# A change to a kernel

A Trainium2 kernel in Tile. Each change is traced through the code before it is run; then its result is given, and at the end why.

## The inputs

From the reference program:

~~~python
kernel_name = 'mk_cond_resid_d4_seqx_r4_9d0153'
~~~

The reference program's inputs, by name, type and shape:

~~~text
x: float32 [32, 64, 1024]
itok_B_78_3631: int32 [32]
itok_B_0_15: int32 [32]
itok_B_1_14: int32 [32]
itok_B_2_6: int32 [32]
L0_cond_log_dt: float32 [64]
L0_cond_C: float32 [64, 64, 2]
L0_cond_log_A_real: float32 [64, 64]
L0_cond_A_imag: float32 [64, 64]
L0_cond_D: float32 [64]
L1_cond_weight: float32 [16, 1024, 1024]
L2_cond_weight: float32 [16, 1024, 1024]
L3_cond_W_gate: float32 [2752, 1024]
L3_cond_W_up: float32 [2752, 1024]
L3_cond_W_down: float32 [1024, 2752]
L3_cond_A_gate: float32 [1, 16, 16, 1024]
L3_cond_B_gate: float32 [1, 16, 2752, 16]
L3_cond_A_up: float32 [1, 16, 16, 1024]
L3_cond_B_up: float32 [1, 16, 2752, 16]
L3_cond_A_down: float32 [1, 16, 16, 2752]
L3_cond_B_down: float32 [1, 16, 1024, 16]
~~~

## The kernel

This version passes the check below.

~~~python
import math
from contextlib import ExitStack
import concourse.bass as bass
import concourse.tile as tile
from concourse import mybir
from concourse._compat import with_exitstack
F32 = mybir.dt.float32
I32 = mybir.dt.int32
AF = mybir.ActivationFunctionType
ALU = mybir.AluOpType
SP = mybir.EngineType.SP
ACT = mybir.EngineType.Activation
P = 128
B, H, L = 32, 64, 1024
NS = 64
KT = L // P
NCK = 4
BC = B // NCK
TC = BC * H
F = 2752
FH = F // 2
FM = (FH + P - 1) // P
BLOCKS = ((0, 6), (6, FM))
MB = 6
SEG = 3
TH = TC // 2
KH = KT // 2
R = 16
NE = 16
NOTHER = BC * KT + BC // 2 + 1
AT_GATED, AT_DOWN = 4, 5
HG = 16
LQ = 32
KROW = P + L
TWO_PI = 2.0 * math.pi
MAGIC = 1.5 * 2.0**23
C1 = 6.28125
C2 = float(int((TWO_PI - C1) * 2.0**20) / 2.0**20)
C3 = TWO_PI - C1 - C2
LN2_HI = 0.693359375
LN2_LO = math.log(2.0) - LN2_HI
PI_IN = 3.1415925
CO_LVAL = 0
CO_PHI = CO_LVAL + 2 * LQ
CO_SGN = CO_PHI + 4
CO_POS = CO_SGN + 1
CO_R = CO_POS + KT
CO_OFF = CO_R + 1
CO_ID = CO_OFF + FM
CO_BM = CO_ID + P
CO_N = CO_BM + TC
@with_exitstack
def kernel_body(
    ctx: ExitStack,
    tc: tile.TileContext,
    consts: bass.AP,
    xt: bass.AP,
    xf: bass.AP,
    ssm: bass.AP,
    lens: bass.AP,
    ids: bass.AP,
    ids_lora: bass.AP,
    w1: bass.AP,
    w2: bass.AP,
    wg: bass.AP,
    wu: bass.AP,
    wd: bass.AP,
    ag: bass.AP,
    au: bass.AP,
    ad: bass.AP,
    bgu: bass.AP,
    bd: bass.AP,
    out: bass.AP,
):
    nc = tc.nc
    cpool = ctx.enter_context(tc.tile_pool(name="cpool", bufs=1))
    xpool = ctx.enter_context(tc.tile_pool(name="xpool", bufs=2))
    wpool = ctx.enter_context(tc.tile_pool(name="wpool", bufs=9))
    psum = ctx.enter_context(
        tc.tile_pool(name="psum", bufs=6, space=bass.MemoryType.PSUM)
    )
    dpool = ctx.enter_context(
        tc.tile_pool(name="dpool", bufs=1, space=bass.MemoryType.DRAM)
    )
    def ps_tile(name):
        return psum.tile([P, 512], F32, tag="ps", name=name)
    def acc_tile(name):
        return psum.tile([P, 512], F32, tag="acc", name=name, bufs=2)
    cst = cpool.tile([P, CO_N], F32, tag="cst", name="cst")
    nc.sync.dma_start(cst, consts)
    ident = cst[:, CO_ID : CO_ID + P]
    bmask = cst[:, CO_BM : CO_BM + TC]
    ids_sb = cpool.tile([1, 3 * B], I32, tag="ids", name="ids_sb")
    nc.sync.dma_start(ids_sb, ids)
    il = cpool.tile([P, NCK], I32, tag="il", name="il")
    nc.sync.dma_start(il, ids_lora)
    rowf = cpool.tile([P, NCK], F32, tag="rowf", name="rowf")
    nc.vector.tensor_scalar(
        rowf, il, float(R), cst[:, CO_R : CO_R + 1], ALU.mult, ALU.add
    )
    rows = cpool.tile([P, NCK, FM], I32, tag="rows", name="rows")
    for c in range(NCK):
        nc.vector.tensor_scalar(
            rows[:, c, :],
            cst[:, CO_OFF : CO_OFF + FM],
            rowf[:, c : c + 1],
            None,
            ALU.add,
        )
    def x_tile(pool, c, tag):
        return pool.tile([P, KT, TC], F32, tag=tag, name=f"x{c}")
    xs = [x_tile(xpool, c, "x") for c in range(2)]
    parked = []
    with tc.tile_pool(name="x2pool", bufs=1) as x2pool:
        late = [x_tile(x2pool, c, f"x{c}") for c in range(2, NCK)]
        convolution(tc, cst, xt, xf, ssm, lens, xs + late, ps_tile)
        for c, x_c in enumerate(late, 2):
            d = dpool.tile([P, KT, TC], F32, tag=f"xd{c}", name=f"xd{c}")
            nc.scalar.dma_start(d, x_c)
            parked.append(d)
    loads = []
    ypool = ctx.enter_context(tc.tile_pool(name="ypool", bufs=2))
    def adapter(w, layer, b0, done):
        c, lo = b0 // BC, (b0 % BC) * H
        es = []
        for b in (b0, b0 + 1):
            with ExitStack() as after:
                if len(loads) > 1:
                    after.enter_context(tc.issue_after(loads[-2]))
                es.append(
                    nc.values_load(
                        ids_sb[0:1, layer * B + b : layer * B + b + 1],
                        engines=[SP],
                        min_val=0,
                        max_val=NE - 1,
                    )
                )
        acc = [acc_tile(f"pa{layer}_{b0}_{i}") for i in range(2)]
        for kt in range(KT):
            if kt:
                yield
            wts = []
            for s, e in enumerate(es):
                wt = wpool.tile([P, L], F32, tag="w", name=f"wa{layer}_{b0 + s}_{kt}")
                load = nc.sync.dma_start(
                    wt, w[bass.ds(e, 1), kt].rearrange("e p f -> p (e f)")
                )
                wts.append(wt)
            for i in range(2):
                for s in range(2):
                    nc.tensor.matmul(
                        acc[i][s * H : (s + 1) * H, :],
                        xs[c][:, kt, lo + s * H : lo + (s + 1) * H],
                        wts[s][:, i * 512 : (i + 1) * 512],
                        start=(kt == 0),
                        stop=(kt == KT - 1),
                    )
        loads.append(load.ins)
        y = ypool.tile([P, L], F32, tag="y", name=f"y{layer}_{b0}")
        for i in range(2):
            nc.scalar.copy(y[:, i * 512 : (i + 1) * 512], acc[i])
        yield
        done.append((c, lo, y, f"{layer}_{b0}"))
    def residual(c, lo, y, name):
        for q in range(0, KT, 4):
            ps = ps_tile(f"py{name}_{q}").rearrange("p (k t) -> p k t", t=P)
            for i in range(4):
                nc.tensor.transpose(
                    ps[:, i, :], y[:, (q + i) * P : (q + i + 1) * P], ident
                )
            cols = xs[c][:, q : q + 4, lo : lo + P]
            nc.vector.tensor_add(cols, ps, cols)
    def adapters(c):
        first, second = [], []
        for i in range(BC // 2 + 1):
            if i < BC // 2:
                yield from adapter(w1, 0, c * BC + 2 * i, first)
            if i > 0:
                yield from adapter(w2, 1, c * BC + 2 * i - 2, second)
                if i < BC // 2:
                    residual(*first[i])
                residual(*second[i - 1])
                yield
            else:
                residual(*first[0])
                yield
    hpool = ctx.enter_context(tc.tile_pool(name="hpool", bufs=1))
    gpool = ctx.enter_context(tc.tile_pool(name="gpool", bufs=2))
    apool = ctx.enter_context(tc.tile_pool(name="apool", bufs=MB))
    def gather(table, c, piece, width, tag, name, bufs):
        t = gpool.tile([P, width], F32, tag=tag, name=name, bufs=bufs)
        nc.gpsimd.indirect_dma_start(
            out=t,
            out_offset=None,
            in_=table,
            in_offset=bass.IndirectOffsetOnAxis(
                ap=rows[:, c, piece : piece + 1], axis=0
            ),
        )
        return t
    cols = []
    def columns(table, c, n, name):
        raw = gpool.tile([P, BC, n, R], F32, tag="raw", name=f"raw_{name}", bufs=1)
        for b in range(BC):
            with ExitStack() as after:
                if len(cols) > 3:
                    after.enter_context(tc.issue_after(cols[-4]))
                e = nc.values_load(
                    ids_sb[0:1, 2 * B + c * BC + b : 2 * B + c * BC + b + 1],
                    engines=[ACT],
                    min_val=0,
                    max_val=NE - 1,
                )
            load = nc.scalar.dma_start(
                raw[:, b], table[bass.ds(e, 1)].rearrange("e p n r -> (e p) n r")
            )
            cols.append(load.ins)
        t = gpool.tile([P, n, BC, R], F32, tag="at", name=f"at_{name}", bufs=1)
        nc.scalar.copy(t, raw.rearrange("p b n r -> p n b r"))
        return t.rearrange("p n b r -> p n (b r)")
    FIRST, SECOND, BOTH = range(3)
    tms = {}
    for name in "gud":
        t = hpool.tile([P, 3, TH], F32, tag=f"tm_{name}", name=f"tm_{name}")
        nc.vector.memset(t, 0.0)
        tms[name] = t
    def low_rank(at, n, x_of, t, name, more=False):
        ps = ps_tile(f"pl_{name}")
        for i in range(n):
            x_i, k = x_of(i)
            for j in range(BC // 2):
                nc.tensor.matmul(
                    ps[2 * R * j : 2 * R * (j + 1), : 2 * H],
                    at[:k, i, 2 * R * j : 2 * R * (j + 1)],
                    x_i[:, 2 * H * j : 2 * H * (j + 1)],
                    start=(i == 0),
                    stop=(i == n - 1),
                )
        for j in range(BC // 2):
            r = slice(2 * R * j, 2 * R * (j + 1))
            half = j * 2 // (BC // 2)
            at_ = slice(2 * H * (j % 2), 2 * H * (j % 2 + 1))
            mask = bmask[r, 2 * H * j : 2 * H * (j + 1)]
            if more:
                v = gpool.tile([P, 2 * H], F32, tag="tv", name=f"tv_{name}_{j}")
                nc.vector.tensor_mul(v[r], ps[r, : 2 * H], mask)
                nc.vector.tensor_add(t[r, half, at_], t[r, half, at_], v[r])
            else:
                nc.vector.tensor_mul(t[r, half, at_], ps[r, : 2 * H], mask)
        q = slice(0, P // 2), slice(P // 2, P)
        nc.vector.tensor_copy(t[q[0], BOTH], t[q[0], FIRST])
        nc.vector.tensor_scalar(t[q[1], BOTH], t[q[1], SECOND], -1.0, None, ALU.mult)
    def stationary(w, n, name):
        s = gpool.tile([P, 3, KH, P], F32, tag="s", name=f"s_{name}")
        a11, a12, a21, a22 = (w[i][:, k, :n, :] for i in (0, 1) for k in (0, 1))
        s1, s2, s4 = (s[:, i, :n, :] for i in range(3))
        nc.vector.tensor_add(s1, a21, a22)
        nc.vector.tensor_sub(s2, s1, a11)
        nc.vector.tensor_sub(a21, a11, a21)
        nc.vector.tensor_sub(s4, a12, s2)
        return a11, a12, s4, a22, s1, s2, a21
    def moving(b11, b12, b21, b22, t1, t2, t3, t4):
        nc.vector.tensor_sub(t3, b22, b12)
        nc.vector.tensor_sub(t1, b12, b11)
        nc.vector.tensor_sub(t2, b22, t1)
        nc.vector.tensor_sub(t4, b21, t2)
        return b11, b21, b22, t4, t1, t2, t3
    def gated(c, m, xb, between):
        n = min(P, FH - m * P)
        bt = gather(bgu, c, m, 4 * P, "bgu", f"bgu_{c}_{m}", 2)
        bt = bt.rearrange("p (g i f) -> p g i f", g=2, i=2)
        cs = []
        for g, w in enumerate((wg, wu)):
            name = f"{c}_{m}_{g}"
            wt = []
            for i in (0, 1):
                t = wpool.tile([P, 2, KH, P], F32, tag="w", name=f"wf{i}_{name}")
                nc.sync.dma_start(t.rearrange("p k s f -> p (k s f)"), w[i, m])
                wt.append(t)
            ws = stationary(wt, KH, name)
            tm = tms["gu"[g]]
            def product(ps, j, start, lora=None):
                for kt in range(KH):
                    nc.tensor.matmul(
                        ps,
                        ws[j][:, kt, :n],
                        xb[j][:, kt, :],
                        start=start and kt == 0,
                        stop=lora is None and kt == KH - 1,
                        skip_group_check=True,
                    )
                if lora is not None:
                    i, tokens = lora
                    nc.tensor.matmul(
                        ps,
                        bt[:, g, i, :n],
                        tm[:, tokens],
                        start=False,
                        stop=True,
                        skip_group_check=True,
                    )
            pa, pb = (ps_tile(f"pf{i}_{name}") for i in range(2))
            (p1, p6), (p7, p5) = ((ps[:n, :TH], ps[:n, TH:]) for ps in (pa, pb))
            cq = gpool.tile([P, 4, TH], F32, tag=f"c{g}", name=f"c_{name}", bufs=1)
            u = gpool.tile([P, TH], F32, tag="u", name=f"u_{name}")
            product(p1, 0, True)
            nc.scalar.copy(u[:n], p1)
            product(p6, 5, False)
            nc.vector.tensor_add(u[:n], p6, u[:n])
            product(p7, 6, True, (1, SECOND))
            nc.vector.tensor_add(cq[:n, 3], p7, u[:n])
            product(p5, 4, False)
            nc.vector.tensor_add(cq[:n, 3], p5, cq[:n, 3])
            product(p1, 1, False, (0, FIRST))
            nc.scalar.copy(cq[:n, 0], p1)
            product(p5, 2, False, (0, SECOND))
            nc.vector.tensor_add(cq[:n, 1], p5, u[:n])
            product(p7, 3, False, (1, BOTH))
            nc.vector.tensor_add(cq[:n, 2], p7, u[:n])
            cs.append(cq)
            between(2 * m + g)
        act = apool.tile([P, 2, TC], F32, tag="act", name=f"act_{c}_{m}")
        a = act[:n].rearrange("p i (t n) -> p (i t) n", t=2)
        nc.scalar.activation(a, cs[0][:n], AF.Sigmoid)
        nc.vector.tensor_mul(a, a, cs[0][:n])
        nc.vector.tensor_mul(a, a, cs[1][:n])
        return act
    def ffn(c, others):
        pieces = [0, 0]
        def other(share, of=2 * FM * AT_GATED + 2 * KH * AT_DOWN):
            pieces[0] += share * NOTHER
            while pieces[1] * of < pieces[0]:
                next(others, None)
                pieces[1] += 1
        def between(i):
            if i == 0 and c and c + 1 < NCK:
                x_n = x_tile(xpool, c + 1, "x")
                nc.sync.dma_start(x_n, parked[c - 1])
                xs.append(x_n)
            other(AT_GATED if i else 0)
        x_c = xs[c]
        for name, table in (("g", ag), ("u", au)):
            at = columns(table, c, KT, f"{name}_{c}")
            low_rank(at, KT, lambda i: (x_c[:, i, :], P), tms[name], f"{name}_{c}")
        xq = [
            x_c[:, k * KH : (k + 1) * KH, t * TH : (t + 1) * TH]
            for k in (0, 1)
            for t in (0, 1)
        ]
        xd = hpool.tile([P, 7, KH, TH], F32, tag="xd", name=f"xd_{c}")
        for i, q in enumerate((0, 2, 3)):
            nc.scalar.copy(xd[:, 4 + i], xq[q])
        xb = moving(*xq, *(xd[:, i] for i in range(4)))
        xb = (xd[:, 4], xd[:, 5], xd[:, 6], *xb[3:])
        for block, (m0, m1) in enumerate(BLOCKS):
            nm = m1 - m0
            at = columns(ad[:, block, :, : 2 * nm], c, 2 * nm, f"d{block}_{c}")
            acts = []
            for m in range(m0, m1):
                acts.append(gated(c, m, xb, between))
            def k_of(m):
                return min(P, FH - m * P)
            def act_of(i):
                k = k_of(m0 + i % nm)
                return acts[i % nm][:k, i // nm], k
            td = tms["d"]
            low_rank(at, 2 * nm, act_of, td, f"d{block}_{c}", more=block > 0)
            last = m1 == FM
            if last:
                bt = gather(bd, c, 0, L, "bd", f"bd_{c}", 1)
            ab = []
            for i, act in enumerate(acts):
                k = k_of(m0 + i)
                t3 = apool.tile([P, 3, TH], F32, tag="actd", name=f"actd_{c}_{m0 + i}")
                q = [act[:k, h, t * TH : (t + 1) * TH] for h in (0, 1) for t in (0, 1)]
                ab.append(moving(*q, q[1], *(t3[:k, j] for j in range(3))))
            for h in range(KH):
                name = f"{c}_{block}_{h}"
                banks = [ps_tile(f"po{j}_{name}") for j in range(4)]
                home = {0: 0, 5: 1, 6: 2, 4: 3, 1: 4, 2: 5, 3: 6}
                pss = [banks[home[j] // 2][:, home[j] % 2 * TH :][:, :TH] for j in range(7)]
                for s0 in range(m0, m1, SEG):
                    nt = min(SEG, m1 - s0)
                    wt = []
                    for i in (0, 1):
                        t = wpool.tile([P, 2, KH, P], F32, tag="w", name=f"wd{i}_{name}_{s0}")
                        nc.sync.dma_start(t[:, :, :nt], wd[i, h, :, :, s0 : s0 + nt])
                        wt.append(t)
                    ws = stationary(wt, nt, f"{name}_{s0}")
                    for j in (0, 5, 6, 4, 1, 2, 3):
                        lora = {1: (0, FIRST), 2: (0, SECOND), 3: (1, BOTH), 6: (1, SECOND)}
                        lora = lora.get(j) if last and s0 + nt == m1 else None
                        for i in range(nt):
                            m = s0 + i
                            k = k_of(m)
                            nc.tensor.matmul(
                                pss[j],
                                ws[j][:k, i, :],
                                ab[m - m0][j],
                                start=(m == m0 and home[j] % 2 == 0),
                                stop=(m == m1 - 1 and lora is None),
                                skip_group_check=True,
                            )
                        if lora is not None:
                            i, tokens = lora
                            o = (h + i * KH) * P
                            nc.tensor.matmul(
                                pss[j],
                                bt[:, o : o + P],
                                td[:, tokens],
                                start=False,
                                stop=True,
                                skip_group_check=True,
                            )
                u = gpool.tile([P, 3, TH], F32, tag="uo", name=f"uo_{name}", bufs=1)
                p1, p2, p3, p4, p5, p6, p7 = pss
                x11, x12, x21, x22 = (
                    x_c[:, h + i * KH, t * TH : (t + 1) * TH] for i in (0, 1) for t in (0, 1)
                )
                u1, u2, u3 = (u[:, i] for i in range(3))
                nc.scalar.copy(u1, p1)
                nc.vector.tensor_add(u2, p6, u1)
                nc.vector.tensor_add(u3, p7, u2)
                nc.vector.tensor_add(x22, p5, x22)
                nc.vector.tensor_add(x12, p5, x12)
                nc.vector.tensor_add(x22, x22, u3)
                nc.vector.tensor_add(x12, x12, u2)
                nc.vector.tensor_add(x11, p2, x11)
                nc.vector.tensor_add(x11, x11, u1)
                nc.vector.tensor_add(x12, p3, x12)
                nc.vector.tensor_add(x21, p4, x21)
                nc.vector.tensor_add(x21, x21, u3)
                if last:
                    for i in (0, 1):
                        ht = h + i * KH
                        nc.scalar.dma_start(out[c, ht], x_c[:, ht, :])
                other(AT_DOWN)
    for _ in adapters(0):
        pass
    for c in range(NCK):
        others = adapters(c + 1) if c + 1 < NCK else iter(())
        ffn(c, others)
        for _ in others:
            pass
def convolution(tc, cst, xt, xf, ssm, lens, xs, ps_tile):
    nc = tc.nc
    with ExitStack() as ctx:
        s1 = ctx.enter_context(tc.tile_pool(name="s1", bufs=1))
        s2 = ctx.enter_context(tc.tile_pool(name="s2", bufs=2))
        s3 = ctx.enter_context(tc.tile_pool(name="s3", bufs=3))
        dram = ctx.enter_context(
            tc.tile_pool(name="kdram", bufs=1, space=bass.MemoryType.DRAM)
        )
        par = s1.tile([P, 6, H], F32, tag="par", name="par")
        nc.sync.dma_start(par, ssm)
        ln = s1.tile([P, B], I32, tag="len", name="ln")
        nc.sync.dma_start(ln, lens.partition_broadcast(P))
        aim, cre, cim, dskip = (par[:, i, :] for i in range(2, 6))
        n_small = [0]
        def small():
            n_small[0] += 1
            return s1.tile([P, H], F32, tag=f"sm{n_small[0]}", name=f"sm{n_small[0]}")
        def col(i):
            return cst[:, i : i + 1]
        def tt(o, a, b, op):
            nc.vector.tensor_tensor(o, a, b, op)
            return o
        def sine(theta, phi, turns, new):
            k, r = new("k"), new("r")
            nc.vector.tensor_scalar(k, theta, 1.0 / TWO_PI, turns, ALU.mult, ALU.add)
            nc.vector.tensor_scalar(k, k, MAGIC, MAGIC, ALU.add, ALU.subtract)
            nc.vector.scalar_tensor_tensor(r, k, -C1, theta, ALU.mult, ALU.add)
            nc.vector.scalar_tensor_tensor(r, k, -C2, r, ALU.mult, ALU.add)
            nc.vector.scalar_tensor_tensor(r, k, -C3, r, ALU.mult, ALU.add)
            nc.vector.tensor_scalar(r, r, phi, PI_IN, ALU.add, ALU.min)
            nc.vector.tensor_scalar(r, r, -PI_IN, None, ALU.max)
            s = new("s")
            nc.scalar.activation(s, r, AF.Sin)
            return s
        def exponential(v):
            n = v.shape[1]
            def new(name, dtype=F32):
                return s1.tile([P, n], dtype, tag=f"ex{name}", name=f"ex{name}")
            k, r, q, e = new("k"), new("r"), new("q"), new("e", I32)
            nc.vector.tensor_scalar(k, v, 1.0 / math.log(2.0), MAGIC, ALU.mult, ALU.add)
            nc.vector.tensor_scalar(k, k, MAGIC, -126.0, ALU.subtract, ALU.max)
            nc.vector.tensor_scalar(k, k, 127.0, None, ALU.min)
            nc.vector.scalar_tensor_tensor(r, k, -LN2_HI, v, ALU.mult, ALU.add)
            nc.vector.scalar_tensor_tensor(r, k, -LN2_LO, r, ALU.mult, ALU.add)
            nc.vector.tensor_scalar(q, r, 1.0 / math.factorial(8), None, ALU.mult)
            for i in range(7, 0, -1):
                nc.vector.scalar_tensor_tensor(
                    q, q, 1.0 / math.factorial(i), r, ALU.add, ALU.mult
                )
            nc.vector.tensor_scalar(e, k, 127.0, None, ALU.add)
            nc.vector.tensor_scalar(e, e, 23, None, ALU.logical_shift_left)
            nc.vector.scalar_tensor_tensor(
                k, q, 1.0, e.bitcast(F32), ALU.add, ALU.mult
            )
            return k
        x, y = small(), small()
        ex = exponential(par[:, 0:2, :].rearrange("p i h -> p (i h)"))
        dt, ea = ex[:, :H], ex[:, H:]
        nc.vector.scalar_tensor_tensor(x, ea, -1.0, dt, ALU.mult, ALU.mult)
        tt(y, aim, dt, ALU.mult)
        t, em, ep = small(), small(), small()
        nc.scalar.activation(t, x, AF.Tanh, scale=0.5)
        nc.vector.tensor_scalar(em, t, -1.0, 1.0, ALU.mult, ALU.add)
        nc.vector.reciprocal(em, em)
        nc.vector.scalar_tensor_tensor(em, t, 2.0, em, ALU.mult, ALU.mult)
        nc.vector.tensor_scalar(ep, em, 1.0, None, ALU.add)
        yh = small()
        nc.vector.tensor_scalar(yh, y, 0.5, None, ALU.mult)
        sh = sine(yh, 0.0, 0.0, lambda _: small())
        ch = sine(yh, math.pi / 2, 0.25, lambda _: small())
        zr, zi, u = small(), small(), small()
        nc.vector.scalar_tensor_tensor(u, ep, 2.0, sh, ALU.mult, ALU.mult)
        tt(zi, u, ch, ALU.mult)
        tt(u, u, sh, ALU.mult)
        tt(zr, em, u, ALU.subtract)
        nr, ni, v = small(), small(), small()
        tt(nr, zr, cre, ALU.mult)
        tt(v, zi, cim, ALU.mult)
        tt(nr, nr, v, ALU.subtract)
        tt(ni, zr, cim, ALU.mult)
        tt(v, zi, cre, ALU.mult)
        tt(ni, ni, v, ALU.add)
        den, w, ctr, cti = small(), small(), small(), small()
        tt(den, ea, ea, ALU.mult)
        tt(w, aim, aim, ALU.mult)
        tt(den, den, w, ALU.add)
        nc.vector.reciprocal(den, den)
        nc.vector.tensor_scalar(den, den, col(CO_SGN), None, ALU.mult)
        tt(ctr, ni, aim, ALU.mult)
        tt(w, nr, ea, ALU.mult)
        tt(ctr, ctr, w, ALU.subtract)
        tt(ctr, ctr, den, ALU.mult)
        tt(cti, ni, ea, ALU.mult)
        tt(w, nr, aim, ALU.mult)
        nc.vector.scalar_tensor_tensor(cti, cti, -1.0, w, ALU.mult, ALU.subtract)
        tt(cti, cti, den, ALU.mult)
        lnf = s1.tile([P, B], F32, tag="lnf", name="lnf")
        nc.vector.tensor_copy(lnf, ln)
        mask = s1.tile([P, KT, B], F32, tag="mask", name="mask")
        for kt in range(KT):
            nc.vector.tensor_scalar(
                mask[:, kt, :], lnf, col(CO_POS + kt), None, ALU.is_gt
            )
        maskf = mask.rearrange("p k b -> p (k b)")
        for c in range(NCK):
            nc.scalar.dma_start(xs[c], xt[:, c])
        zero = s1.tile([HG, P], F32, tag="zero", name="zero")
        nc.vector.memset(zero, 0.0)
        def kernels(g):
            h0 = g * HG
            shape = [P, HG, LQ]
            def over_l(ap):
                return ap[:, h0 : h0 + HG].unsqueeze(2).to_broadcast(shape)
            def over_h(at):
                return cst[:, at : at + LQ].unsqueeze(1).to_broadcast(shape)
            n = [0]
            def big(tag):
                n[0] += 1
                return s1.tile(shape, F32, tag=f"b{tag}", name=f"b{tag}{g}_{n[0]}")
            def powers(at, tag):
                theta, rho = big(f"th{tag}"), big(f"rho{tag}")
                tt(theta, over_l(y), over_h(at), ALU.mult)
                tt(rho, over_l(x), over_h(at), ALU.mult)
                nc.scalar.activation(rho, rho, AF.Exp)
                return theta, rho
            th1, rho1 = powers(CO_LVAL, "1")
            th2, rho2 = powers(CO_LVAL + LQ, "2")
            def flat_sine(theta, i, tag):
                return sine(
                    theta.rearrange("p h l -> p (h l)"),
                    col(CO_PHI + i),
                    col(CO_PHI + 2 + i),
                    lambda q: big(q if q == "k" else f"{q}{tag}").rearrange("p h l -> p (h l)"),
                ).rearrange("p (h l) -> p h l", l=LQ)
            p1 = flat_sine(th1, 0, "p")
            q1 = flat_sine(th1, 1, "q")
            p2 = flat_sine(th2, 0, "e")
            gt = s2.tile(shape, F32, tag="gt", name=f"gt{g}")
            et = s2.tile(shape, F32, tag="et", name=f"et{g}")
            tt(et, p2, rho2, ALU.mult)
            tt(p1, p1, over_l(ctr), ALU.mult)
            tt(q1, q1, over_l(cti), ALU.mult)
            tt(p1, p1, q1, ALU.add)
            tt(gt, p1, rho1, ALU.mult)
            ps = ps_tile(f"pk{g}")
            for i in range(HG):
                nc.tensor.matmul(
                    ps[:LQ, i * LQ : (i + 1) * LQ],
                    gt[:, i, :],
                    et[:, i, :],
                    start=True,
                    stop=True,
                )
            ks = s2.tile([LQ, HG, LQ], F32, tag="ks", name=f"ks{g}")
            nc.vector.tensor_copy(ks.rearrange("a h b -> a (h b)"), ps[:LQ, : HG * LQ])
            k0 = ks[0:1, :, 0]
            tt(k0, k0, dskip[0:1, h0 : h0 + HG], ALU.add)
            kp = dram.tile([HG, KROW], F32, tag=f"kp{g}", name=f"kp{g}")
            nc.scalar.dma_start(kp[:, :P], zero)
            nc.scalar.dma_start(kp[:, P:].rearrange("h (a b) -> a h b", b=LQ), ks)
            return kp
        def convolve(g, kp):
            for h0 in range(0, HG, 4):
                ha = g * HG + h0
                uf = s3.tile([P, 4, KT, B], F32, tag="uf", name=f"uf{ha}")
                nc.sync.dma_start(uf, xf[:, ha : ha + 4])
                tmp = s2.tile([P, 4, KT * B], F32, tag="tmp", name=f"tmp{ha}")
                for i in range(0, 4, 2):
                    hk = s3.tile([P, 2, L], F32, tag="hk", name=f"hk{ha + i}")
                    nc.sync.dma_start(
                        hk,
                        bass.AP(
                            tensor=kp.tensor,
                            offset=kp[h0 + i : h0 + i + 1, 1:2].offset,
                            ap=[[1, P], [KROW, 2], [1, L]],
                        ),
                    )
                    ps = ps_tile(f"pc{ha + i}").rearrange("p (i t) -> p i t", i=2)
                    for j in range(2):
                        for d in range(KT):
                            nc.tensor.matmul(
                                ps[:, j, d * B :],
                                hk[:, j, d * P : (d + 1) * P],
                                uf[:, i + j, : KT - d, :].rearrange("p k b -> p (k b)"),
                                start=(d == 0),
                                stop=(d == KT - 1),
                            )
                    tt(
                        tmp[:, i : i + 2, :],
                        ps,
                        maskf.unsqueeze(1).to_broadcast([P, 2, KT * B]),
                        ALU.mult,
                    )
                tv = tmp.rearrange("p i (k b) -> p k b i", b=B)
                for c in range(NCK):
                    xv = xs[c].rearrange("p k (b h) -> p k b h", h=H)[
                        :, :, :, ha : ha + 4
                    ]
                    tt(xv, xv, tv[:, :, c * BC : (c + 1) * BC, :], ALU.add)
        ready = kernels(0)
        for g in range(H // HG):
            nxt = kernels(g + 1) if g + 1 < H // HG else None
            convolve(g, ready)
            ready = nxt
def _constants(np):
    p = np.arange(P)
    im = p >= NS
    c = np.zeros((P, CO_N), np.float32)
    c[:, CO_LVAL : CO_LVAL + LQ] = LQ * np.arange(LQ)
    c[:, CO_LVAL + LQ : CO_LVAL + 2 * LQ] = np.arange(LQ)
    for i, turns in enumerate((np.where(im, 0.0, 0.25), np.where(im, 0.25, 0.5))):
        c[:, CO_PHI + i] = TWO_PI * turns
        c[:, CO_PHI + 2 + i] = turns
    c[:, CO_SGN] = np.where(im, -2.0, 2.0)
    c[:, CO_POS : CO_POS + KT] = p[:, None] + P * np.arange(KT)
    c[:, CO_R] = p % R
    c[:, CO_OFF : CO_OFF + FM] = NE * R * np.arange(FM)
    c[:, CO_ID : CO_ID + P] = np.eye(P)
    c[:, CO_BM : CO_BM + TC] = 0.5 * (p[:, None] // R == np.arange(TC) // H)
    return c
def _layouts(np, v):
    cont = np.ascontiguousarray
    def pad(a, axis, size):
        width = [(0, 0)] * a.ndim
        width[axis] = (0, size - a.shape[axis])
        return np.pad(a, width)
    x = v["x"]
    xt = x.reshape(NCK, TC, KT, P).transpose(3, 0, 2, 1)
    xf = x.reshape(B, H, KT, P)[..., ::-1].transpose(3, 1, 2, 0)
    def states(a):
        return np.concatenate([a.T, a.T])
    c = v["L0_cond_C"]
    ssm = np.stack(
        [
            np.broadcast_to(v["L0_cond_log_dt"], (P, H)),
            states(v["L0_cond_log_A_real"]),
            states(v["L0_cond_A_imag"]),
            states(c[..., 0]),
            states(c[..., 1]),
            np.broadcast_to(v["L0_cond_D"], (P, H)),
        ],
        axis=1,
    )
    def adapters(w):
        return w.transpose(0, 2, 1).reshape(NE, KT, P, L)
    def halves(w, axis):
        w = np.moveaxis(w, axis, 0).reshape(2, FH, -1)
        return pad(w, 1, FM * P).reshape(2, FM, P, -1)
    def hidden(w):
        w = halves(w, 0).reshape(2, FM, P, KT, P)
        return w.transpose(0, 1, 4, 3, 2).reshape(2, FM, P, L)
    wd = halves(v["L3_cond_W_down"], 1).reshape(2, FM, P, 2, KH, P)
    wd = wd.transpose(3, 4, 2, 0, 1, 5)
    def a_columns(a):
        return a[0].reshape(NE, R, KT, P).transpose(0, 3, 2, 1)
    ag, au = a_columns(v["L3_cond_A_gate"]), a_columns(v["L3_cond_A_up"])
    a = halves(v["L3_cond_A_down"][0].reshape(NE * R, F), 1)
    a = a.reshape(2, FM, P, NE, R).transpose(3, 2, 0, 1, 4)
    ad = np.zeros((NE, len(BLOCKS), P, 2 * MB, R), np.float32)
    for i, (m0, m1) in enumerate(BLOCKS):
        ad[:, i, :, : 2 * (m1 - m0)] = a[:, :, :, m0:m1].reshape(NE, P, -1, R)
    def b_rows(b):
        b = halves(b[0].transpose(1, 0, 2).reshape(F, NE * R), 0)
        return b.transpose(1, 3, 0, 2).reshape(FM, NE * R, 2 * P)
    bgu = np.stack([b_rows(v["L3_cond_B_gate"]), b_rows(v["L3_cond_B_up"])], axis=2)
    bd = v["L3_cond_B_down"][0].transpose(0, 2, 1).reshape(NE * R, L)
    ids = np.stack([v["itok_B_0_15"], v["itok_B_1_14"], v["itok_B_2_6"]])
    ids = ids.reshape(1, 3 * B)
    lora = np.repeat(v["itok_B_2_6"].reshape(NCK, BC), R, axis=1).T
    arrays = {
        "consts": _constants(np),
        "xt": xt,
        "xf": xf,
        "ssm": ssm,
        "lens": v["itok_B_78_3631"],
        "ids": ids,
        "ids_lora": lora,
        "w1": adapters(v["L1_cond_weight"]),
        "w2": adapters(v["L2_cond_weight"]),
        "wg": hidden(v["L3_cond_W_gate"]),
        "wu": hidden(v["L3_cond_W_up"]),
        "wd": wd,
        "ag": ag,
        "au": au,
        "ad": ad,
        "bgu": bgu.reshape(FM * NE * R, 4 * P),
        "bd": bd,
    }
    return {k: cont(a) for k, a in arrays.items()}
def kernel(**inputs):
    import numpy as np
    import concourse.bacc as bacc
    from concourse.bass_utils import run_bass_kernel_spmd
    arrays = _layouts(np, {k: np.asarray(a) for k, a in inputs.items()})
    nc = bacc.Bacc("TRN2", target_bir_lowering=False, num_devices=1)
    args = [
        nc.dram_tensor(
            f"in_{k}", a.shape, mybir.dt.from_np(a.dtype), kind="ExternalInput"
        ).ap()
        for k, a in arrays.items()
    ]
    out = nc.dram_tensor("out_y", (NCK, KT, P, TC), F32, kind="ExternalOutput").ap()
    with tile.TileContext(nc) as tc:
        kernel_body(tc, *args, out)
    r = run_bass_kernel_spmd(
        nc, [{f"in_{k}": a for k, a in arrays.items()}], core_ids=[0]
    )
    y = r.results[0]["out_y"]
    y = y.reshape(NCK, KT, P, BC, H).transpose(0, 3, 4, 1, 2)
    return np.ascontiguousarray(y.reshape(B, H, L))
~~~

## The check

Each version is built for the chip and then run in the instruction-level simulator with its race detector on. The run must end, and the outputs must be finite and agree with the reference within bounds. A version can fail by a data race, a semaphore race, a deadlock, NaN or inf, wrong values, a read of memory that it has not written, or a refusal by the build. The simulator fills memory that was never written with NaN and refuses most reads of bytes that still belong to an earlier tile. Tile gives a tile its slot at its first write; tiles of one tag take their slots in the order in which the code first writes them, while other ready work may be reordered; a deadlock over slots is found when the kernel is built. The race detector takes semaphore waits and drains, with what follows from them, as order. Queue order serves between TensorE's matmuls and transposes, except in the row-tile case below; on another engine it does not order a compute instruction's write after an earlier compute instruction's read, whatever the distance. It also counts as data races, when nothing orders them, two engines on one PSUM bank and 32-partition quadrant, reads included; two matmuls from different row tiles of one tiling mode into one bank and quadrant; and two Pool instructions in which different Q7 cores both read or both write the same 16 partitions, the cores being counted from each operand's start partition. A wait on an engine's compute instruction covers its earlier compute instructions. Most reads of SBUF or PSUM bytes last written under another tensor's name are refused, padding included.

## Change 1, to the kernel above

~~~diff
--- before.py
+++ after.py
@@ -8,6 +8,7 @@
 I32 = mybir.dt.int32
 AF = mybir.ActivationFunctionType
 ALU = mybir.AluOpType
+PE = mybir.EngineType.PE
 SP = mybir.EngineType.SP
 ACT = mybir.EngineType.Activation
 P = 128
@@ -27,7 +28,7 @@
 KH = KT // 2
 R = 16
 NE = 16
-NOTHER = BC * KT + BC // 2 + 1
+NPIECE = 2 * BC
 AT_GATED, AT_DOWN = 4, 5
 HG = 16
 LQ = 32
@@ -120,7 +121,7 @@
             parked.append(d)
     loads = []
     ypool = ctx.enter_context(tc.tile_pool(name="ypool", bufs=2))
-    def adapter(w, layer, b0, done):
+    def adapter(w, layer, b0, pending):
         c, lo = b0 // BC, (b0 % BC) * H
         es = []
         for b in (b0, b0 + 1):
@@ -137,8 +138,10 @@
                 )
         acc = [acc_tile(f"pa{layer}_{b0}_{i}") for i in range(2)]
         for kt in range(KT):
-            if kt:
+            if kt == KH:
                 yield
+            if kt == (c == 0) and pending:
+                residual(*pending.pop())
             wts = []
             for s, e in enumerate(es):
                 wt = wpool.tile([P, L], F32, tag="w", name=f"wa{layer}_{b0 + s}_{kt}")
@@ -159,8 +162,8 @@
         y = ypool.tile([P, L], F32, tag="y", name=f"y{layer}_{b0}")
         for i in range(2):
             nc.scalar.copy(y[:, i * 512 : (i + 1) * 512], acc[i])
+        pending.append((c, lo, y, f"{layer}_{b0}"))
         yield
-        done.append((c, lo, y, f"{layer}_{b0}"))
     def residual(c, lo, y, name):
         for q in range(0, KT, 4):
             ps = ps_tile(f"py{name}_{q}").rearrange("p (k t) -> p k t", t=P)
@@ -171,19 +174,14 @@
             cols = xs[c][:, q : q + 4, lo : lo + P]
             nc.vector.tensor_add(cols, ps, cols)
     def adapters(c):
-        first, second = [], []
-        for i in range(BC // 2 + 1):
-            if i < BC // 2:
-                yield from adapter(w1, 0, c * BC + 2 * i, first)
+        pending = []
+        n = BC // 2
+        for i in range(n + 1):
+            if i < n:
+                yield from adapter(w1, 0, c * BC + 2 * i, pending)
             if i > 0:
-                yield from adapter(w2, 1, c * BC + 2 * i - 2, second)
-                if i < BC // 2:
-                    residual(*first[i])
-                residual(*second[i - 1])
-                yield
-            else:
-                residual(*first[0])
-                yield
+                yield from adapter(w2, 1, c * BC + 2 * i - 2, pending)
+        residual(*pending.pop())
     hpool = ctx.enter_context(tc.tile_pool(name="hpool", bufs=1))
     gpool = ctx.enter_context(tc.tile_pool(name="gpool", bufs=2))
     apool = ctx.enter_context(tc.tile_pool(name="apool", bufs=MB))
@@ -218,10 +216,10 @@
         t = gpool.tile([P, n, BC, R], F32, tag="at", name=f"at_{name}", bufs=1)
         nc.scalar.copy(t, raw.rearrange("p b n r -> p n b r"))
         return t.rearrange("p n b r -> p n (b r)")
-    FIRST, SECOND, BOTH = range(3)
+    FIRST, SECOND = slice(0, P // 2), slice(P // 2, P)
     tms = {}
     for name in "gud":
-        t = hpool.tile([P, 3, TH], F32, tag=f"tm_{name}", name=f"tm_{name}")
+        t = hpool.tile([P, TH], F32, tag=f"tm_{name}", name=f"tm_{name}")
         nc.vector.memset(t, 0.0)
         tms[name] = t
     def low_rank(at, n, x_of, t, name, more=False):
@@ -238,18 +236,25 @@
                 )
         for j in range(BC // 2):
             r = slice(2 * R * j, 2 * R * (j + 1))
-            half = j * 2 // (BC // 2)
             at_ = slice(2 * H * (j % 2), 2 * H * (j % 2 + 1))
             mask = bmask[r, 2 * H * j : 2 * H * (j + 1)]
             if more:
                 v = gpool.tile([P, 2 * H], F32, tag="tv", name=f"tv_{name}_{j}")
                 nc.vector.tensor_mul(v[r], ps[r, : 2 * H], mask)
-                nc.vector.tensor_add(t[r, half, at_], t[r, half, at_], v[r])
+                nc.vector.tensor_add(t[r, at_], t[r, at_], v[r])
             else:
-                nc.vector.tensor_mul(t[r, half, at_], ps[r, : 2 * H], mask)
-        q = slice(0, P // 2), slice(P // 2, P)
-        nc.vector.tensor_copy(t[q[0], BOTH], t[q[0], FIRST])
-        nc.vector.tensor_scalar(t[q[1], BOTH], t[q[1], SECOND], -1.0, None, ALU.mult)
+                nc.vector.tensor_mul(t[r, at_], ps[r, : 2 * H], mask)
+    def expand(pairs, t):
+        for pair in pairs:
+            for rows_, (ps, b, start) in zip((FIRST, SECOND), pair):
+                nc.tensor.matmul(
+                    ps,
+                    b[rows_],
+                    t[rows_],
+                    start=start,
+                    stop=True,
+                    skip_group_check=True,
+                )
     def stationary(w, n, name):
         s = gpool.tile([P, 3, KH, P], F32, tag="s", name=f"s_{name}")
         a11, a12, a21, a22 = (w[i][:, k, :n, :] for i in (0, 1) for k in (0, 1))
@@ -269,6 +274,8 @@
         n = min(P, FH - m * P)
         bt = gather(bgu, c, m, 4 * P, "bgu", f"bgu_{c}_{m}", 2)
         bt = bt.rearrange("p (g i f) -> p g i f", g=2, i=2)
+        b0 = bt[SECOND, :, 0, :n]
+        nc.vector.tensor_sub(b0, b0, bt[SECOND, :, 1, :n])
         cs = []
         for g, w in enumerate((wg, wu)):
             name = f"{c}_{m}_{g}"
@@ -279,44 +286,37 @@
                 wt.append(t)
             ws = stationary(wt, KH, name)
             tm = tms["gu"[g]]
-            def product(ps, j, start, lora=None):
+            def product(ps, j, start):
                 for kt in range(KH):
                     nc.tensor.matmul(
                         ps,
                         ws[j][:, kt, :n],
                         xb[j][:, kt, :],
                         start=start and kt == 0,
-                        stop=lora is None and kt == KH - 1,
+                        stop=kt == KH - 1,
                         skip_group_check=True,
                     )
-                if lora is not None:
-                    i, tokens = lora
-                    nc.tensor.matmul(
-                        ps,
-                        bt[:, g, i, :n],
-                        tm[:, tokens],
-                        start=False,
-                        stop=True,
-                        skip_group_check=True,
-                    )
-            pa, pb = (ps_tile(f"pf{i}_{name}") for i in range(2))
-            (p1, p6), (p7, p5) = ((ps[:n, :TH], ps[:n, TH:]) for ps in (pa, pb))
+            pa, pb, pc = (ps_tile(f"pf{i}_{name}")[:n, :TH] for i in range(3))
             cq = gpool.tile([P, 4, TH], F32, tag=f"c{g}", name=f"c_{name}", bufs=1)
             u = gpool.tile([P, TH], F32, tag="u", name=f"u_{name}")
-            product(p1, 0, True)
-            nc.scalar.copy(u[:n], p1)
-            product(p6, 5, False)
-            nc.vector.tensor_add(u[:n], p6, u[:n])
-            product(p7, 6, True, (1, SECOND))
-            nc.vector.tensor_add(cq[:n, 3], p7, u[:n])
-            product(p5, 4, False)
-            nc.vector.tensor_add(cq[:n, 3], p5, cq[:n, 3])
-            product(p1, 1, False, (0, FIRST))
-            nc.scalar.copy(cq[:n, 0], p1)
-            product(p5, 2, False, (0, SECOND))
-            nc.vector.tensor_add(cq[:n, 1], p5, u[:n])
-            product(p7, 3, False, (1, BOTH))
-            nc.vector.tensor_add(cq[:n, 2], p7, u[:n])
+            bg = bt[:, g, :, :n]
+            product(pa, 0, True)
+            nc.scalar.copy(u[:n], pa)
+            product(pb, 5, True)
+            nc.scalar.copy(cq[:n, 3], pb)
+            nc.vector.tensor_add(u[:n], cq[:n, 3], u[:n])
+            product(pc, 6, True)
+            nc.vector.tensor_add(cq[:n, 3], pc, u[:n])
+            expand((((pa, bg[:, 0], False), (pb, bg[:, 1], True)),), tm)
+            product(pa, 1, False)
+            nc.scalar.copy(cq[:n, 0], pa)
+            product(pb, 4, False)
+            nc.vector.tensor_add(cq[:n, 3], pb, cq[:n, 3])
+            product(pc, 3, False)
+            expand((((pc, bg[:, 1], False), (pb, bg[:, 0], False)),), tm)
+            nc.vector.tensor_add(cq[:n, 2], pc, u[:n])
+            product(pb, 2, False)
+            nc.vector.tensor_add(cq[:n, 1], pb, u[:n])
             cs.append(cq)
             between(2 * m + g)
         act = apool.tile([P, 2, TC], F32, tag="act", name=f"act_{c}_{m}")
@@ -325,19 +325,7 @@
         nc.vector.tensor_mul(a, a, cs[0][:n])
         nc.vector.tensor_mul(a, a, cs[1][:n])
         return act
-    def ffn(c, others):
-        pieces = [0, 0]
-        def other(share, of=2 * FM * AT_GATED + 2 * KH * AT_DOWN):
-            pieces[0] += share * NOTHER
-            while pieces[1] * of < pieces[0]:
-                next(others, None)
-                pieces[1] += 1
-        def between(i):
-            if i == 0 and c and c + 1 < NCK:
-                x_n = x_tile(xpool, c + 1, "x")
-                nc.sync.dma_start(x_n, parked[c - 1])
-                xs.append(x_n)
-            other(AT_GATED if i else 0)
+    def prepare(c):
         x_c = xs[c]
         for name, table in (("g", ag), ("u", au)):
             at = columns(table, c, KT, f"{name}_{c}")
@@ -351,7 +339,22 @@
         for i, q in enumerate((0, 2, 3)):
             nc.scalar.copy(xd[:, 4 + i], xq[q])
         xb = moving(*xq, *(xd[:, i] for i in range(4)))
-        xb = (xd[:, 4], xd[:, 5], xd[:, 6], *xb[3:])
+        return (xd[:, 4], xd[:, 5], xd[:, 6], *xb[3:])
+    def ffn(c, xb, others):
+        x_c = xs[c]
+        ready = None
+        due = [0, 0]
+        def other(share, of=2 * FM * AT_GATED + (2 * KH - 2) * AT_DOWN):
+            due[0] += share * (NPIECE + 1)
+            while due[1] * of < due[0]:
+                next(others, None)
+                due[1] += 1
+        def between(i):
+            if i == 0 and c and c + 1 < NCK:
+                x_n = x_tile(xpool, c + 1, "x")
+                nc.sync.dma_start(x_n, parked[c - 1])
+                xs.append(x_n)
+            other(AT_GATED)
         for block, (m0, m1) in enumerate(BLOCKS):
             nm = m1 - m0
             at = columns(ad[:, block, :, : 2 * nm], c, 2 * nm, f"d{block}_{c}")
@@ -364,18 +367,23 @@
                 k = k_of(m0 + i % nm)
                 return acts[i % nm][:k, i // nm], k
             td = tms["d"]
-            low_rank(at, 2 * nm, act_of, td, f"d{block}_{c}", more=block > 0)
             last = m1 == FM
             if last:
                 bt = gather(bd, c, 0, L, "bd", f"bd_{c}", 1)
+                bt = bt.rearrange("p (i h f) -> p i h f", i=2, f=P)
+                nc.vector.tensor_sub(bt[SECOND, 0], bt[SECOND, 0], bt[SECOND, 1])
             ab = []
             for i, act in enumerate(acts):
                 k = k_of(m0 + i)
-                t3 = apool.tile([P, 3, TH], F32, tag="actd", name=f"actd_{c}_{m0 + i}")
+                t3 = apool.tile([P, 4, TH], F32, tag="actd", name=f"actd_{c}_{m0 + i}")
                 q = [act[:k, h, t * TH : (t + 1) * TH] for h in (0, 1) for t in (0, 1)]
-                ab.append(moving(*q, q[1], *(t3[:k, j] for j in range(3))))
+                ab.append(moving(*q, *(t3[:k, j] for j in range(4))))
             for h in range(KH):
                 name = f"{c}_{block}_{h}"
+                if last and h == KH - 1 and c + 1 < NCK:
+                    for _ in others:
+                        pass
+                    ready = prepare(c + 1)
                 banks = [ps_tile(f"po{j}_{name}") for j in range(4)]
                 home = {0: 0, 5: 1, 6: 2, 4: 3, 1: 4, 2: 5, 3: 6}
                 pss = [banks[home[j] // 2][:, home[j] % 2 * TH :][:, :TH] for j in range(7)]
@@ -388,8 +396,6 @@
                         wt.append(t)
                     ws = stationary(wt, nt, f"{name}_{s0}")
                     for j in (0, 5, 6, 4, 1, 2, 3):
-                        lora = {1: (0, FIRST), 2: (0, SECOND), 3: (1, BOTH), 6: (1, SECOND)}
-                        lora = lora.get(j) if last and s0 + nt == m1 else None
                         for i in range(nt):
                             m = s0 + i
                             k = k_of(m)
@@ -398,20 +404,20 @@
                                 ws[j][:k, i, :],
                                 ab[m - m0][j],
                                 start=(m == m0 and home[j] % 2 == 0),
-                                stop=(m == m1 - 1 and lora is None),
+                                stop=(m == m1 - 1),
                                 skip_group_check=True,
                             )
-                        if lora is not None:
-                            i, tokens = lora
-                            o = (h + i * KH) * P
-                            nc.tensor.matmul(
-                                pss[j],
-                                bt[:, o : o + P],
-                                td[:, tokens],
-                                start=False,
-                                stop=True,
-                                skip_group_check=True,
+                        if j == 4 and last and s0 + nt == m1:
+                            b = bt[:, :, h]
+                            expand(
+                                (
+                                    ((pss[1], b[:, 0], False), (pss[4], b[:, 1], False)),
+                                    ((pss[3], b[:, 1], False), (pss[2], b[:, 0], False)),
+                                ),
+                                td,
                             )
+                    if h == 0 and s0 == m0:
+                        low_rank(at, 2 * nm, act_of, td, f"d{block}_{c}", more=block > 0)
                 u = gpool.tile([P, 3, TH], F32, tag="uo", name=f"uo_{name}", bufs=1)
                 p1, p2, p3, p4, p5, p6, p7 = pss
                 x11, x12, x21, x22 = (
@@ -434,14 +440,15 @@
                     for i in (0, 1):
                         ht = h + i * KH
                         nc.scalar.dma_start(out[c, ht], x_c[:, ht, :])
-                other(AT_DOWN)
-    for _ in adapters(0):
-        pass
-    for c in range(NCK):
-        others = adapters(c + 1) if c + 1 < NCK else iter(())
-        ffn(c, others)
-        for _ in others:
+                if not last or h < KH - 2:
+                    other(AT_DOWN)
+        return ready
+    with tc.manual_schedule(engines={PE}):
+        for _ in adapters(0):
             pass
+        xb = prepare(0)
+        for c in range(NCK):
+            xb = ffn(c, xb, adapters(c + 1) if c + 1 < NCK else iter(()))
 def convolution(tc, cst, xt, xf, ssm, lens, xs, ps_tile):
     nc = tc.nc
     with ExitStack() as ctx:
~~~

### Trace

1. Hunks in order.
- `PE` added; `NOTHER` becomes `NPIECE = 16`.
- `adapter`: yields at `kt == KH` and at the end; a pending `residual` is issued at kt 0 (kt 1 for chunk 0). Touches tags `y` (2 slots), `acc` (2), `ps` (6) and `xs[c]`.
- `adapters`: one `pending` list.
- `FIRST`, `SECOND` become partition halves 0-63 and 64-127; `tm_*` shrinks to [P, 256].
- `expand`: K=64 matmuls from two row tiles into PSUM.
- `gated`: subtraction on `bt[SECOND]`; three banks `pa, pb, pc`; new product order.
- `prepare` split out; `ffn` pacing changed.
- Down path: `bd` subtraction, `actd` widened to 4, `low_rank` moved inside h=0, `prepare(c+1)` at the last h, `expand` after j=4.
- Main loop under `tc.manual_schedule(engines={PE})`.

2. Adapter order, n=4: A1(0), A1(1), A2(0), A1(2), A2(1), A1(3), A2(2), A2(3). Each pops the previous one's residual. Does an adapter read columns whose residual is still pending? A2(0) needs A1(0), popped inside A1(1). A2(3) needs A1(3), popped inside A2(2). The popped residual always belongs to a different pair than the one being read: A2(0) pops A1(1), A2(3) pops A2(2). The last is closed by `residual(*pending.pop())`. For `y`: the previous tile is consumed before the next is written, so 2 slots suffice.

3. Pacing. 8 adapters × 2 yields = 16, plus the final step = 17. `of` = 88 + 30 = 118. Gated contributes 22×4 = 88; down contributes 4 + 2 = 6 calls × 5 = 30. `between(0)` appends `xs[c+1]` before `other`, so the first `next` finds it. Tag `x`: x(c+1) takes the slot of x(c-1), whose output DMAs are issued earlier.

4. `tm` layout. j=0,1 write rows 0-63, j=2,3 rows 64-127, columns `at_` 0:128 or 128:256. Rows 0-63 hold the first token half, rows 64-127 the second. Off-diagonal blocks keep the memset zero. Moving `t[rows_]` is [64, 256] and stationary `b[rows_]` is [64, n], with equal start partitions, which is legal.

5. Gated values. Write Li_F, Li_S for half i, and rows SECOND of index 0 hold B0−B1.
- u = P1 + P6; cq3 = P7 + u.
- First expand: pa += L0_F; pb = L1_S with `start=True`.
- pa += P2, so cq0 = P1 + P2 + L0_F.
- pb = L1_S + P5, so cq3 = u + P7 + P5 + L1_S.
- pc = P7 + P4 + L1_F, so cq2 = u + that.
- pb += (L0−L1)_S + P3, so cq1 = u + P5 + P3 + L0_S.
These match the four quadrants. Each group has its own bank, so `start=True` on pb clears no other group's bits.

6. Gated bank conflicts across row tiles. pa gets FIRST, then full-row products. pb gets SECOND twice, with full products and a DVE read between. pc gets FIRST only. No bank sees both 64-row tiles.

7. Down banks. `home` gives: bank0 = pss0, pss5; bank1 = pss6, pss4; bank2 = pss1, pss2; bank3 = pss3. The expand issues, in order:
- FIRST → pss1 (bank2)
- SECOND → pss4 (bank1)
- FIRST → pss3 (bank3)
- SECOND → pss2 (bank2)
Bank2 is written by row tile 0-63 (columns 0:256) and by row tile 64-127 (columns 256:512), both in the 64-row mode and over all 128 output partitions. What orders the first and the fourth? Only two other tiled matmuls lie between them, and no reader on another engine. They are halves of one tile, `banks[2]`, with disjoint columns. The Trainium skill, PSUM — Partial Sum Buffer, states that different row tiles cannot access one bank together and that software must synchronise them. The check says queue order does not serve across row tiles. Their inputs, `bt` and `td`, are produced long before. A wait on a PE instruction between them would have to come from a dependency, and the printed lines give none. This is an unordered pair, first met at c=0, block 1, h=0, s0=9.

8. Down values, for completeness. In block 1 the segments are s0 = 6 (nt 3) and 9 (nt 2), so at s0=9 the bits of pss1, pss2 and pss3 are set and `start=False` accumulates.
- p2 = pss1 gets L0_F → x11.
- p5 = pss4 gets L1_S → x22 and x12.
- p4 = pss3 gets L1_F → x21.
- p3 = pss2 gets (L0−L1)_S → x12, which totals L0_S.
The arithmetic is right. `td` for block 1 is accumulated at h=0, s0=6, before the expand at s0=9. `moving` now leaves `act` intact, so the late `low_rank` reads the original data.

9. PSUM slots with PE in fixed order. At h=0, s0=m0: banks 0-3 are live and `pl_d` makes 5 of 6. Gated holds 3, and residual banks come in `between` after all readers are issued. At h=3, `prepare` runs before the banks are written. The `acc` pair stays open across a yield, with only one adapter open at a time. No PSUM cycle.

10. One-slot tags under fixed PE order.
- `at`: at_d is first written at the top of the block and released after `low_rank` at h=0. Its readers depend on acts, which do not need `at`. at_g(c+1) comes at h=3, after that release.
- `xd`: xd(c+1) waits on the gated products of c, which are earlier on PE.
- `actd` and `act`: 6 slots for blocks of 6 and 5; block 1 acts wait on the block 0 down matmuls, which are earlier.
- `w`: a gated step holds 2 slots, an adapter step 2, out of 9.
No slot cycle is visible. The behaviour of `manual_schedule` is not in the printed lines.

11. SBUF per partition: `actd` grows by 6 × 1 KiB and `tm` shrinks by 3 × 2 KiB, net zero. The new `tensor_sub` calls have both inputs at partition 64. `bt` is fully written by its gather before being read.

12. Weighing. Values, slots and space close. The one fault is bank2 in the down expand: two row tiles of one mode with only queue order between them, present on every schedule since PE order is the code order. The forecast is a data race reported there in chunk 0.

Verdict before the run: it fails with a data race (chance of passing: 22 in 100).

### Result

The version failed with a data race.

~~~text
PsumBankConflict: PSUM bank conflict (core 0): PE WRITE(po2_0_1_0_5043) and the earlier PE WRITE(po2_0_1_0_5043) both use PSUM bank 1, partitions 0-31, and nothing orders them: the earlier instruction is PE instruction #2262 and engine PE is only synchronized with PE instructions through #2253. PSUM collision: two Tensor Engine matmuls from different row tiles (stationary operands at SBUF partitions 0 and 64, tiling mode 64x128) write the same PSUM bank quadrant (partitions 0-127 and 0-127) without ordering. The PE array runs different row tiles of one tiling mode concurrently; on trn2 this is NRT error 1004 (PSUM_COLLISION) at 4 or more fp32 columns per matmul and silently wrong sums at 1-2 columns.
Prior Instruction I-5145 :  PE Matmult wait:S[DVE_49]>=718 out=[dt.float32@po2_0_1_0_5043_set:[[512, 128], [1, 256]]] in=[dt.float32@tm_d_1279_set:[[256, 64], [1, 256]], dt.float32@bd_0_5011_set:[[1024, 64], [1, 128]]] start_tensor_calc=False stop_tensor_calc=True tile_size=(64, 128) tile_position=(0, 0)  update:S[PE_49]++1
Current Instruction I-5148 :  PE Matmult out=[dt.float32@po2_0_1_0_5043_set+256:[[512, 128], [1, 256]]] in=[dt.float32@tm_d_1279_set+16384:[[256, 64], [1, 256]], dt.float32@bd_0_5011_set+65536:[[1024, 64], [1, 128]]] start_tensor_calc=False stop_tensor_calc=True tile_size=(64, 128) tile_position=(64, 0) 
~~~

## Trying a fix

Step 7 found this. `po2_0_1_0` is `banks[2]`: I-5145, tile_position (0, 0), is the write of pss[1], and I-5148, position (64, 0) and offset +256, that of pss[2]. The earlier one is PE #2262, while PE is synchronized only through #2253.

~~~diff
--- before.py
+++ after.py
@@ -386,5 +386,5 @@
                     ready = prepare(c + 1)
                 banks = [ps_tile(f"po{j}_{name}") for j in range(4)]
-                home = {0: 0, 5: 1, 6: 2, 4: 3, 1: 4, 2: 5, 3: 6}
+                home = {0: 0, 5: 1, 6: 2, 4: 3, 1: 4, 3: 5, 2: 6}
                 pss = [banks[home[j] // 2][:, home[j] % 2 * TH :][:, :TH] for j in range(7)]
                 for s0 in range(m0, m1, SEG):
~~~

Both FIRST targets, 1 and 3, now share `banks[2]`; the SECOND targets use `banks[1]` and `banks[3]`. Product 1 still starts bank 2 before product 3, and product 2 starts bank 3, so no partial sum is lost. Four banks remain, first written in the same order. Reuse of a slot passes through its readers. The remaining risk is a fault in later chunks or in `manual_schedule` that the first race hid. Chance of passing: 86 in 100.

The patched version passed the check.

The pass confirms that putting `pss[2]` alone in `banks[3]`, beside no FIRST target, removes the race, and that the `home` line by itself is enough: no `j` order had to change. It also shows that no fault in later chunks was hidden behind it. The patched version was not run on a chip. It cures the fault without added order, and keeps the whole change and the four banks. In the printed code no other `expand` call writes one bank from both row tiles.

## Why change 1 failed

The deciding rule is in the message: different row tiles of one tiling mode run concurrently, so queue order does not separate their writes to one bank and quadrant. The Trainium skill, PSUM — Partial Sum Buffer, agrees and reports error 1004 on trn2 at four or more fp32 columns; these write 256, so a chip may be harmed too (not run).

Before the change the same `home` was safe because the low-rank matmuls contracted over all 128 rows.

The trace in hindsight. Step 7 decided it, down to the pair and the place. One clause of it is overstated: at h=0 `td` is not produced long before, since `low_rank` writes it after the s0=6 segment, just ahead of the segment that issues `expand`. This does not order the pair. Step 7 rested on Tile adding no wait between these two matmuls into one tile, which is not in the printed lines; the message bears it out, since the later matmul shows no wait. Step 10 left `manual_schedule` open; the build accepted it and found no slot deadlock. The failing run stopped at the race, but the patched version keeps the arithmetic of steps 5 and 8 and passed, which supports those value checks. The trace named no second fault, and none showed.

To carry over. When a 128-row matmul is split into 64-row matmuls from partitions 0 and 64, map each output to its PSUM bank. Two row tiles of one tiling mode must not write one bank and quadrant, even at disjoint columns, unless a semaphore wait or a drain, or what follows from one, orders them.
